# Feed-forward software pipeline: down projection, finish, dequantisation scale and second-bias add moved to later stages, with prologue and tail rewritten around a `needed` helper

A Trainium2 kernel in raw Bass, reviewed for correctness before it was run.

## The reference

~~~python
import numpy as np
import jax
import jax.numpy as jnp
def _softmax(x, axis=-1):
    return jax.nn.softmax(x, axis=axis)
def _gelu(x):
    return jax.nn.gelu(x, approximate=True)
def _silu(x):
    return jax.nn.silu(x)
def _sigmoid(x):
    return jax.nn.sigmoid(x)
def _layernorm(x, axis=-1, eps=1e-05):
    m = jnp.mean(x, axis=axis, keepdims=True)
    v = jnp.var(x, axis=axis, keepdims=True)
    return (x - m) / jnp.sqrt(v + eps)
def _scatter_add(tgt, idx, src, axis=0):
    return tgt.at[idx].add(src)
def _segment_sum(src, seg, n):
    return jax.ops.segment_sum(src, seg, n)
kernel_name = 'mk_xattn_ffn_d1_seqx_r4_c04711'
def setup_inputs(seed: int=0):
    np.random.seed(seed)
    _w = jnp.asarray
    def _rec_inputs():
        import jax
        import jax.numpy as jnp
        _rk = jax.random.key(seed)
        x = -0.0003929 + 0.9999 * jax.random.normal(jax.random.fold_in(_rk, 1), (4, 512, 256), jnp.float32)
        _lenS = 512 - jax.random.randint(jax.random.fold_in(_rk, 7), (4,), 0, max(1, 512 // 4) + 1, jnp.int32)
        _lenS2 = 512 - jax.random.randint(jax.random.fold_in(_rk, 8), (4,), 0, max(1, 512 // 4) + 1, jnp.int32)
        _ctx_1024P = jax.random.normal(jax.random.fold_in(_rk, 11), (4, 16, 256), jnp.float32)
        _ctx_1024c = jax.random.dirichlet(jax.random.fold_in(_rk, 511), 0.3 * jnp.ones((16,), jnp.float32), (4, 512))
        _ctx_1024t = jnp.einsum('bsk,bkd->bsd', _ctx_1024c, _ctx_1024P)
        _ctx_1024t = _ctx_1024t * jax.lax.rsqrt(jnp.mean(jnp.square(_ctx_1024t)) + 1e-12) * 0.953939
        ctx_1024 = 2.81802e-05 + 1.00001 * (_ctx_1024t + 0.3 * jax.random.normal(jax.random.fold_in(_rk, 611), (4, 512, 256), jnp.float32))
        return (x, ctx_1024)
    x, ctx_1024 = _rec_inputs()
    def _L0_xattn_setup():
        import math
        import jax, jax.numpy as jnp
        import numpy as np
        D_MODEL = 256
        N_HEADS = 16
        D_K = D_MODEL // N_HEADS
        def _autocorr_forward(queries, keys, values, Wq, bq, Wk, bk, Wv, bv, Wo, bo):
            B, L, D = queries.shape
            H, dk = (N_HEADS, D_K)
            q = (queries @ Wq.T + bq).reshape(B, L, H, dk)
            k = (keys @ Wk.T + bk).reshape(B, L, H, dk)
            v = (values @ Wv.T + bv).reshape(B, L, H, dk)
            qf = jnp.fft.rfft(q, axis=1)
            kf = jnp.fft.rfft(k, axis=1)
            corr = jnp.fft.irfft(qf * jnp.conj(kf), n=L, axis=1).mean(axis=-1)
            corr = corr.transpose(0, 2, 1)
            topk = min(max(1, int(math.log(L))), L)
            weights, delays = jax.lax.top_k(corr, topk)
            w = jax.nn.softmax(weights, axis=-1)
            idx = (jnp.arange(L)[None, None, None, :] - delays[..., None]) % L
            v_h = v.transpose(0, 2, 1, 3)
            gathered = jnp.take_along_axis(v_h[:, :, None], idx[..., None], axis=3)
            out = (w[..., None, None] * gathered).sum(axis=2)
            out = out.transpose(0, 2, 1, 3).reshape(B, L, D)
            return out @ Wo.T + bo
        key = jax.random.key(seed)
        ks = jax.random.split(key, 12)
        B, L, D = (8, 512, D_MODEL)
        scale = 1.0 / math.sqrt(D)
        inp = {'queries': jax.random.normal(ks[0], (B, L, D), jnp.float32), 'keys': jax.random.normal(ks[1], (B, L, D), jnp.float32), 'values': jax.random.normal(ks[2], (B, L, D), jnp.float32), 'Wq': jax.random.normal(ks[3], (D, D), jnp.float32) * scale, 'bq': jnp.zeros((D,), jnp.float32), 'Wk': jax.random.normal(ks[4], (D, D), jnp.float32) * scale, 'bk': jnp.zeros((D,), jnp.float32), 'Wv': jax.random.normal(ks[5], (D, D), jnp.float32) * scale, 'bv': jnp.zeros((D,), jnp.float32), 'Wo': jax.random.normal(ks[6], (D, D), jnp.float32) * scale, 'bo': jnp.zeros((D,), jnp.float32)}
        return inp
    _L0_xattn_all = _L0_xattn_setup()
    _L0_xattn_in = {k: v for k, v in _L0_xattn_all.items() if k in ('Wq', 'bq', 'Wk', 'bk', 'Wv', 'bv', 'Wo', 'bo')}
    del _L0_xattn_all
    def _L0_ffn_setup():
        import jax, jax.numpy as jnp
        import numpy as np
        EPS = 1e-05
        def rmsnorm(x):
            return x * jax.lax.rsqrt(jnp.mean(x * x, axis=-1, keepdims=True) + EPS)
        def act_quant(x):
            scale = 127.0 / jnp.clip(jnp.max(jnp.abs(x), axis=-1, keepdims=True), 1e-05)
            q = jnp.clip(jnp.round(x * scale), -128.0, 127.0) / scale
            return x + jax.lax.stop_gradient(q - x)
        def weight_quant(w):
            scale = 1.0 / jnp.clip(jnp.mean(jnp.abs(w)), 1e-05)
            q = jnp.clip(jnp.round(w * scale), -1.0, 1.0) / scale
            return w + jax.lax.stop_gradient(q - w)
        def bitlinear(x, w, b):
            xq = act_quant(rmsnorm(x))
            wq = weight_quant(w)
            return jnp.einsum('bsd,fd->bsf', xq, wq) + b
        key = jax.random.key(seed)
        k0, k1, k2 = jax.random.split(key, 3)
        B, S, D, F = (2, 2048, 256, 1024)
        x = jax.random.normal(k0, (B, S, D), dtype=jnp.float32)
        w1 = jax.random.normal(k1, (F, D), dtype=jnp.float32) * (1.0 / np.sqrt(D))
        b1 = jnp.zeros((F,), dtype=jnp.float32)
        w2 = jax.random.normal(k2, (D, F), dtype=jnp.float32) * (1.0 / np.sqrt(F))
        b2 = jnp.zeros((D,), dtype=jnp.float32)
        return {'x': x, 'w1': w1, 'b1': b1, 'w2': w2, 'b2': b2}
    _L0_ffn_all = _L0_ffn_setup()
    _L0_ffn_in = {k: v for k, v in _L0_ffn_all.items() if k in ('w1', 'b1', 'w2', 'b2')}
    del _L0_ffn_all
    return {'x': x, 'ctx_1024': ctx_1024, 'L0_xattn_Wq': _L0_xattn_in['Wq'], 'L0_xattn_bq': _L0_xattn_in['bq'], 'L0_xattn_Wk': _L0_xattn_in['Wk'], 'L0_xattn_bk': _L0_xattn_in['bk'], 'L0_xattn_Wv': _L0_xattn_in['Wv'], 'L0_xattn_bv': _L0_xattn_in['bv'], 'L0_xattn_Wo': _L0_xattn_in['Wo'], 'L0_xattn_bo': _L0_xattn_in['bo'], 'L0_ffn_w1': _L0_ffn_in['w1'], 'L0_ffn_b1': _L0_ffn_in['b1'], 'L0_ffn_w2': _L0_ffn_in['w2'], 'L0_ffn_b2': _L0_ffn_in['b2']}
def reference(x, ctx_1024, L0_xattn_Wq, L0_xattn_bq, L0_xattn_Wk, L0_xattn_bk, L0_xattn_Wv, L0_xattn_bv, L0_xattn_Wo, L0_xattn_bo, L0_ffn_w1, L0_ffn_b1, L0_ffn_w2, L0_ffn_b2):
    import jax
    import jax.numpy as jnp
    def _L0_xattn_ref(queries, keys, values, Wq, bq, Wk, bk, Wv, bv, Wo, bo):
        import math
        import jax, jax.numpy as jnp
        import numpy as np
        D_MODEL = 256
        N_HEADS = 16
        D_K = D_MODEL // N_HEADS
        def _autocorr_forward(queries, keys, values, Wq, bq, Wk, bk, Wv, bv, Wo, bo):
            B, L, D = queries.shape
            H, dk = (N_HEADS, D_K)
            q = (queries @ Wq.T + bq).reshape(B, L, H, dk)
            k = (keys @ Wk.T + bk).reshape(B, L, H, dk)
            v = (values @ Wv.T + bv).reshape(B, L, H, dk)
            qf = jnp.fft.rfft(q, axis=1)
            kf = jnp.fft.rfft(k, axis=1)
            corr = jnp.fft.irfft(qf * jnp.conj(kf), n=L, axis=1).mean(axis=-1)
            corr = corr.transpose(0, 2, 1)
            topk = min(max(1, int(math.log(L))), L)
            weights, delays = jax.lax.top_k(corr, topk)
            w = jax.nn.softmax(weights, axis=-1)
            idx = (jnp.arange(L)[None, None, None, :] - delays[..., None]) % L
            v_h = v.transpose(0, 2, 1, 3)
            gathered = jnp.take_along_axis(v_h[:, :, None], idx[..., None], axis=3)
            out = (w[..., None, None] * gathered).sum(axis=2)
            out = out.transpose(0, 2, 1, 3).reshape(B, L, D)
            return out @ Wo.T + bo
        return _autocorr_forward(queries, keys, values, Wq, bq, Wk, bk, Wv, bv, Wo, bo)
    def _L0_ffn_ref(x, w1, b1, w2, b2):
        import jax, jax.numpy as jnp
        import numpy as np
        EPS = 1e-05
        def rmsnorm(x):
            return x * jax.lax.rsqrt(jnp.mean(x * x, axis=-1, keepdims=True) + EPS)
        def act_quant(x):
            scale = 127.0 / jnp.clip(jnp.max(jnp.abs(x), axis=-1, keepdims=True), 1e-05)
            q = jnp.clip(jnp.round(x * scale), -128.0, 127.0) / scale
            return x + jax.lax.stop_gradient(q - x)
        def weight_quant(w):
            scale = 1.0 / jnp.clip(jnp.mean(jnp.abs(w)), 1e-05)
            q = jnp.clip(jnp.round(w * scale), -1.0, 1.0) / scale
            return w + jax.lax.stop_gradient(q - w)
        def bitlinear(x, w, b):
            xq = act_quant(rmsnorm(x))
            wq = weight_quant(w)
            return jnp.einsum('bsd,fd->bsf', xq, wq) + b
        h = bitlinear(x, w1, b1)
        h = jax.nn.gelu(h, approximate=False)
        return bitlinear(h, w2, b2)
    x = x + _L0_xattn_ref(_layernorm(x, axis=-1), ctx_1024, ctx_1024, L0_xattn_Wq, L0_xattn_bq, L0_xattn_Wk, L0_xattn_bk, L0_xattn_Wv, L0_xattn_bv, L0_xattn_Wo, L0_xattn_bo)
    x = x + _L0_ffn_ref(_layernorm(x, axis=-1), L0_ffn_w1, L0_ffn_b1, L0_ffn_w2, L0_ffn_b2)
    return x
_drawn_inputs = setup_inputs
def setup_inputs(seed=0):
    import zlib
    import numpy as np
    out = dict(_drawn_inputs(seed))
    spreads = {'L0_xattn_bq': (0.0, 0.1),
     'L0_xattn_bk': (0.0, 0.1),
     'L0_xattn_bv': (0.0, 0.1),
     'L0_xattn_bo': (0.0, 0.1),
     'L0_ffn_b1': (0.0, 0.1),
     'L0_ffn_b2': (0.0, 0.1)}
    factors = {}
    for name, (base, spread) in spreads.items():
        noise = np.random.default_rng([zlib.crc32(name.encode()), seed]).standard_normal(out[name].shape)
        drawn = base * np.exp(spread * noise) if base else spread * noise
        out[name] = jnp.asarray(drawn.astype(out[name].dtype))
    for name, factor in factors.items():
        out[name] = (out[name] * factor).astype(out[name].dtype)
    return out
~~~

## The kernel before

This version passed the check below.

Parts that the change does not touch are left out, as marked.

~~~python
from contextlib import ExitStack
import numpy as np
import concourse.bass as bass
import concourse.mybir as mybir
F32 = mybir.dt.float32
BF16 = mybir.dt.bfloat16
I16 = mybir.dt.int16
I32 = mybir.dt.int32
ALU = mybir.AluOpType
ACT = mybir.ActivationFunctionType
AX = mybir.AxisListType
P = 128
NB, L, D = 4, 512, 256
H, DK = 16, 16
FF = 1024
NA = L // P
NC = D // P
NK = FF // P
TOPK = 6
NG = 2
GR = NB // NG * H
RE_E, IM_E, RE_O, IM_O = range(4)
NPART = 6
EPS = 1e-5
ABSENT = -3.0e38
SLOT = {0: 0, 3: 1, 2: 2, 1: 3}
def dft_constants():
# ... lines 28 to 32 left out
    def cos(f, n):
        return np.cos(theta * (np.multiply.outer(f, n) % L))
    def sin(f, n):
        return np.sin(theta * (np.multiply.outer(f, n) % L))
    im0 = -sin(t, even[:64])
    im0[:, 0] = np.cos(np.pi * t)
# ... lines 39 to 44 left out
    def im_even(n):
        rows = -c_even * sin(even, n)
        rows[0] = np.cos(np.pi * n) / L
        return rows
    to_corr = np.stack([c_even * cos(even, tau), im_even(tau), c * cos(odd, tau), -c * sin(odd, tau)], axis=1) / DK
    sign = np.where(np.arange(P) < 64, 1.0, -1.0)[:, None]
# ... lines 51 to 55 left out
    parts = np.stack([-np.isin(k, (1, 2, 4)).astype(float), -(k == 2).astype(float)], axis=1)
    return [np.ascontiguousarray(a, dtype=np.float32) for a in (forward, to_corr, to_out, np.eye(P), parts)]
def build(nc, x, ctx, wq_t, wkv_t, wo_t, bq, bkv, bo, w1_t, b1, w2_t, b2, c_forward, c_corr, c_out, c_eye, c_parts, out):
    es = ExitStack()
    with es:
        def sb(name, shape, dt=F32):
            return es.enter_context(nc.sbuf_tensor(name, shape, dt))
        def sem(name):
            return es.enter_context(nc.semaphore(name))
# ... lines 65 to 154 left out
        hscale = sb("hscale", [P, NA])
        hdeq = sb("hdeq", [P, NA])
        hround = c_f[:].rearrange("p c n -> p (c n)").bitcast(I16).rearrange("p (k n) -> p k n", k=2)
        hq = kv_f[:, 0, 0:2, :].rearrange("p t n -> p (t n)").bitcast(BF16).rearrange("p (k n) -> p k n", k=2)
        hq_t = kv_f[:, 0, 2:4, :].rearrange("p t n -> p (t n)").bitcast(BF16).rearrange("p (k c r) -> p k c r", k=2, c=NK)
        wsum = sb("wsum", [P, 2])
        wtot = sb("wtot", [P, 2])
        wmean = sb("wmean", [P, 2])
        wscale = sb("wscale", [P, 2])
        wdeq = sb("wdeq", [P, 2])
        half_neg = sb("half_neg", [P, NA])
        one_neg = sb("one_neg", [P, NA])
        eps = sb("eps", [P, 1])
        eps1 = sb("eps1", [P, NA])
        eps2 = sb("eps2", [P, NA])
        c127 = sb("c127", [P, NA])
        ones = sb("ones", [P, NA, 3])
        warm = sb("warm", [P, 1])
        psum = es.enter_context(nc.psum_tensor("psum", [P, 8, L], F32))
        def bank(i):
            return psum[:, i, :]
        K_BANKS, Q_BANKS, A_BANKS = 0, 4, 6
        I_BANKS, O_BANKS, X_BANKS = 6, 2, 4
        M_BANKS = (A_BANKS, 0)
        H_BANKS, Y_BANKS, T_BANKS = 0, 4, 6
        def tile(m, j, back):
            return m - (back - j + NA - 1) // NA, (j - back) % NA, m * NA + (j - back)
        def t_bank(i):
            return bank(T_BANKS + i).bitcast(BF16)
        def x_bank(i):
            return bank(X_BANKS + i).bitcast(BF16)
        def rows(g):
            return slice(g * GR, (g + 1) * GR)
        s = {}
        for name in ("c_fwd_in", "wq_in", "wkv_in", "bias_in", "late_in", "b1_in", "b1_step", "b1_made", "s_full_made", "s_hi_made", "s_part_made", "s_mid_made", "aug_made", "w1_in", "w2_in", "x_in0", "x_in1", "x_in2", "x_in3", "c_in0", "c_in1", "c_in2", "c_in3",
                     "consts", "stats_made", "mv_made", "rstd_t", "rstd_made", "xn_made", "x_sum_made", "xs_made",
                     "c_sum_made", "cs_made", "spec_done", "spec_copied", "q_done", "kv_done", "kv_copied",
                     "bkv_made", "kv_biased", "q_biased", "prod_made", "prod_used", "res_made",
                     "wabs_made", "wtot_made", "wmean_made", "wdeq_made", "wscale_made", "w_step", "w_quantised",
                     "cross_a", "cross_made", "corr_done", "corr_copied", "max_made", "neg_made", "sent_made",
                     "rest_made", "exp_made", "mask_made", "gsum_made", "grec_made", "g_made", "g_t_done", "g_t_copied",
                     "g_sum_made", "gs_made", "g_f_done", "g_f_copied", "g_ready",
                     "m_ab", "out_re_made", "m_cd", "out_im_made", "at_done", "pm_copied", "at_used",
                     "stats2_made", "mv2_made", "xc_made", "xmax_made", "xv_made", "xve_made", "xr_made", "xraw_made", "xm_made", "xinv_made", "xscale_made", "xround", "xq_made", "b2_added",
                     "xt_done", "xt_copied", "h_done", "hid_made", "hss_made", "hmax_made", "hms_made", "hr_made", "hr127_made", "hm_made", "hinv_made", "hdeq_made",
                     "hscale_made", "hround", "hq_made", "ht_done", "ht_copied", "y_done", "y_made",
                     "stored"):
            s[name] = sem(name)
        x_v = x.rearrange("b (a p) d -> p b a d", p=P)
        ctx_v = ctx.rearrange("b (a p) d -> p b a d", p=P)
        out_v = out.rearrange("b (a p) d -> p b a d", p=P)
        def by_heads(ap):
            return ap.rearrange("p f (h d) -> p f h d", d=DK)
        block = es.enter_context(nc.Block())
        @block.sync
        def _(sp):
# ... lines 211 to 231 left out
            for n in (2, 3):
                sp.wait_ge(s["cs_made"], n - 1)
                sp.dma_start(ctx_in[:, n % 2], ctx_v[:, n]).then_inc(s[f"c_in{n}"], 16)
            with sp.Fori(0, NB) as m:
                for j in range(NA):
                    sp.wait_ge(s["y_made"], m * NA + (j + 1))
                    sp.dma_start(out_v[:, m, j], res[:, m, j]).then_inc(s["stored"], 16)
            sp.wait_ge(s["stored"], 16 * NA * NB)
        LATE = 5 * 16
        @block.tensor
        def _(pe):
            def spectrum(dst, even, odd, c, done):
                cols = slice(c * P, (c + 1) * P)
                parts = dst.rearrange("q (k f) -> q k f", k=4)
                pe.matmul(parts[:, 0:2, 0:64], even[:, 0, cols], forward[:, 0:128].rearrange("p (k f) -> p k f", k=2),
                          start=True, stop=False)
                pe.matmul(parts[:, 0:2, 64:128], even[:, 1, cols], forward[:, 128:256].rearrange("p (k f) -> p k f", k=2),
                          start=False, stop=False)
                pe.matmul(dst[:, 256:512], odd[:, 0, cols], forward[:, 256:512], start=False, stop=False)
                pe.matmul(dst[:, 256:512], odd[:, 1, cols], forward[:, 512:768], start=False, stop=True).then_inc(done, 1)
            pe.wait_ge(s["c_fwd_in"], 16)
            def transform(n, between=None):
                for k in range(2):
                    even, odd, made = ((c_even, c_odd, s["cs_made"]), (x_even, x_odd, s["xs_made"]))[k]
                    pe.wait_ge(made, n + 1)
                    for c in range(NC):
                        if n or k:
                            pe.wait_ge(s["spec_copied"], n * 4 + (2 * k + c - 1))
                        if (n, k) == (3, 0):
# ... lines 261 to 310 left out
            def spectrum_g(g):
# ... lines 312 to 314 left out
                for part in range(2):
                    pe.matmul(gf[0:64, part, :], forward[:, part * 64:(part + 1) * 64], g_even[:, 0, r], start=True, stop=True)
                    pe.matmul(gf[64:128, part, :], forward[:, 128 + part * 64:128 + (part + 1) * 64], g_even[:, 1, r], start=True, stop=True)
                for part in range(2):
                    pe.matmul(gf[:, 2 + part, :], forward[:, 256 + part * P:256 + (part + 1) * P], g_odd[:, 0, r], start=True, stop=False)
                    mm = pe.matmul(gf[:, 2 + part, :], forward[:, 512 + part * P:512 + (part + 1) * P], g_odd[:, 1, r], start=False, stop=True)
                mm.then_inc(s["g_f_done"], 1)
            transform(0)
# ... lines 323 to 339 left out
            def project(n, half):
# ... lines 341 to 347 left out
                mm.then_inc(s["at_done"], 1)
            def turn_x(n):
                pe.wait_ge(s["aug_made"], n + 1)
                pe.wait_ge(s["xq_made"], n + 1)
                if n:
                    pe.wait_ge(s["xt_copied"], n * 2)
                t = x_bank(0).rearrange("p (a c r) -> p a c r", a=NA, c=NC)
                for a in range(NA):
                    for c in range(NC):
                        pe.transpose(t[:, a, c, :], xq[:, a, c * P:(c + 1) * P], eye16[:])
                for a in range(NA):
                    mm = pe.transpose(x_bank(1)[0:NPART, a * P:(a + 1) * P], aug[:, a, :], eye16[:])
                mm.then_inc(s["xt_done"], 1)
            inverse(0, 0)
            inverse(0, 1)
            correlate(1)
            project(0, 0)
            project(0, 1)
            inverse(1, 0)
            inverse(1, 1)
            turn_g(1)
            spectrum_g(1)
            project(1, 0)
            project(1, 1)
            pe.wait_ge(s["consts"], 3)
            for n in (2, 3):
                inverse(n, 0)
                inverse(n, 1)
                turn_x(n - 2)
                project(n, 0)
                project(n, 1)
            def up(m, j, first=False):
                _, _, t = tile(m, j, 0)
                if j == 0:
                    pe.wait_ge(s["xt_copied"], m * 2 + 2)
                if not first or j >= 2:
                    pe.wait_ge(s["hid_made"], t - 1)
                for half in range(2):
                    cols = slice(half * L, (half + 1) * L)
                    dst = bank(H_BANKS + 2 * (j % 2) + half)
                    for c in range(NC):
                        pe.matmul(dst, xq_t[:, m, j, c, :], w1q[:, c, cols], start=(c == 0), stop=False)
                    mm = pe.matmul(dst, aug_t[:, m, j, :], b1_rows[:, cols], start=False, stop=True)
                mm.then_inc(s["h_done"], 1)
            def turn_h(m, j, first=False):
                m, j, t = tile(m, j, 2)
                pe.wait_ge(s["hq_made"], t + 1)
                if not first or j >= 2:
                    pe.wait_ge(s["ht_copied"], t - 1)
                for k in range(NK):
                    mm = pe.transpose(t_bank(j % 2)[:, k * P:(k + 1) * P], hq[:, j % 2, k * P:(k + 1) * P], eye16[:])
                mm.then_inc(s["ht_done"], 1)
            def down(m, j):
                m, j, t = tile(m, j, 3)
                pe.wait_ge(s["ht_copied"], t + 1)
                for k in range(NK):
                    mm = pe.matmul(psum[:, Y_BANKS + j % 2, 0:D], hq_t[:, j % 2, k, :], w2q[:, k, :],
                                   start=(k == 0), stop=(k == NK - 1))
                mm.then_inc(s["y_done"], 1)
            pe.wait_ge(s["w_quantised"], 2)
            pe.wait_ge(s["b1_made"], 1)
            pe.wait_ge(s["at_used"], 4 * NB)
            up(0, 0, True)
            up(0, 1, True)
            turn_x(2)
            up(0, 2, True)
            turn_h(0, 2, True)
            up(0, 3, True)
            pe.wait_ge(s["xt_copied"], 2 * NB - 2)
            down(0, 3)
            turn_h(0, 3, True)
            for j in range(NA):
                up(1, j)
                if j == 0:
                    pe.wait_ge(s["y_made"], 1)
                    turn_x(3)
                    pe.wait_ge(s["xt_copied"], 2 * NB)
                down(1, j)
                turn_h(1, j)
            with pe.Fori(2, NB) as m:
                for j in range(NA):
                    up(m, j)
                    down(m, j)
                    turn_h(m, j)
            down(NB, 0)
            turn_h(NB, 0)
            down(NB, 1)
            turn_h(NB, 1)
            down(NB, 2)
        @block.scalar
        def _(act):
            def copy_spectra(n, k):
                for c in range(NC):
                    act.wait_ge(s["spec_done"], n * 4 + (2 * k + c + 1))
                    act.copy((c_f, x_f)[k][:, c, :], bank(A_BANKS + c)).then_inc(s["spec_copied"], 1)
            def copy_kv(n, ft):
                act.wait_ge(s["kv_done"], n * 4 + (ft + 1))
                act.copy(kv_f[:, n, ft, :], bank(K_BANKS + ft)).then_inc(s["kv_copied"], 1)
            def exponents(g):
                act.wait_ge(s["neg_made"], g + 1)
                act.wait_ge(s["corr_copied"], g + 1)
                act.activation(expd[:], corr[:, 0:L], ACT.Exp, bias=neg_top[:, 0:1]).then_inc(s["exp_made"], 1)
            def copy_g(g):
                act.wait_ge(s["g_t_done"], g + 1)
                act.copy(g_t[:, :, rows(g)], psum[:, M_BANKS[g] + 1, 0:NA * GR].rearrange("p (a n) -> p a n", a=NA)).then_inc(s["g_t_copied"], 1)
            act.wait_ge(s["consts"], 1)
            act.activation(warm[:], half_neg[:, 0:1], ACT.Exp)
            for n in range(NB):
                copy_spectra(n, 0)
                if n:
                    copy_spectra(n, 1)
                for ft in range(4):
                    copy_kv(n, ft)
                if n == 0:
                    copy_spectra(n, 1)
                if n == 2:
                    exponents(0)
                    copy_g(0)
            def inverse_copy(n, c):
                act.wait_ge(s["at_done"], n * 4 + (c + 1))
                act.copy(pm[:, c], psum[:, I_BANKS + c, 0:2 * P]).then_inc(s["pm_copied"], 1)
            def centre(n):
                act.wait_ge(s["mv2_made"], n + 1)
                if n:
                    act.wait_ge(s["xround"], n)
                for a in range(NA):
                    ins = act.activation(xc[:, a, :], res[:, n, a, :], ACT.Identity, bias=mv[:, a, 0:1], scale=-1.0)
                ins.then_inc(s["xc_made"], 1)
            def copy_x(n):
                act.wait_ge(s["xt_done"], n + 1)
                act.copy(aug_t[:, n].rearrange("k a r -> k (a r)").bitcast(I32), x_bank(1)[0:NPART, 0:NA * P].bitcast(I32)).then_inc(s["xt_copied"], 1)
                act.copy(xq_t[:, n].rearrange("p a c r -> p (a c r)").bitcast(I32), x_bank(0).bitcast(I32)).then_inc(s["xt_copied"], 1)
            inverse_copy(0, 0)
            inverse_copy(0, 1)
            exponents(1)
            act.activation(warm[:], half_neg[:, 0:1], ACT.Gelu)
            inverse_copy(1, 0)
            inverse_copy(1, 1)
            copy_g(1)
            centre(0)
            for n in (2, 3):
                inverse_copy(n, 0)
                inverse_copy(n, 1)
                centre(n - 1)
                copy_x(n - 2)
            def gelu(m, j, first=False):
                _, _, t = tile(m, j, 0)
                act.wait_ge(s["h_done"], t + 1)
                if not first:
                    act.wait_ge(s["hq_made"], t - 3)
                hb = psum[:, H_BANKS + 2 * (j % 2):H_BANKS + 2 * (j % 2) + 2, :].rearrange("p k n -> p (k n)")
                act.activation(hid[j], hb, ACT.Gelu, scale=xdeq[:, m, j:j + 1]).then_inc(s["hid_made"], 1)
            def square(m, j):
                _, _, t = tile(m, j, 0)
                act.wait_ge(s["hid_made"], t + 1)
                act.activation(hsquare, hid[j], ACT.Square, scale=FF ** -0.5, accum_out=hss[:, j:j + 1]).then_inc(s["hss_made"], 1)
            def copy_h(m, j, first=False):
                m, j, t = tile(m, j, 2)
                act.wait_ge(s["ht_done"], t + 1)
                if not first:
                    act.wait_ge(s["y_done"], t - 1)
                act.copy(hq_t[:, j % 2].rearrange("p k r -> p (k r)").bitcast(I32), t_bank(j % 2).bitcast(I32)).then_inc(s["ht_copied"], 1)
            gelu(0, 0, True)
            square(0, 0)
            gelu(0, 1, True)
            square(0, 1)
            copy_x(2)
            for j in (2, 3):
                gelu(0, j, True)
                copy_h(0, j, True)
                square(0, j)
            for j in range(NA):
                gelu(1, j)
                if j == 0:
                    copy_x(3)
                copy_h(1, j)
                square(1, j)
            with act.Fori(2, NB) as m:
                for j in range(NA):
                    gelu(m, j)
                    copy_h(m, j)
                    square(m, j)
            copy_h(NB, 0)
            copy_h(NB, 1)
        @block.vector
        def _(dve):
            def normalise(n):
                for a in range(NA):
                    ins = dve.bn_stats(stats[:, a, :], res[:, n, a, :])
                ins.then_inc(s["stats_made"], 1)
                dve.wait_ge(s["stats_made"], n + 1)
                for a in range(NA):
                    ins = dve.bn_aggr(mv[:, a, :], stats[:, a, :])
                ins.then_inc(s["mv_made"], 1)
                dve.wait_ge(s["rstd_made"], n + 1)
                for a in range(NA):
                    ins = dve.tensor_scalar(xn[:, a, :], res[:, n, a, :], mv[:, a, 0:1], rstd[:, a:a + 1], ALU.subtract, ALU.mult)
                ins.then_inc(s["xn_made"], 1)
            def combine_x(n):
                dve.wait_ge(s["xn_made"], n + 1)
                dve.tensor_tensor(x_sum[:], xn[:, 0:2, :], xn[:, 2:4, :], ALU.add).then_inc(s["x_sum_made"], 1)
                if n:
                    dve.wait_ge(s["spec_done"], n * 4)
                dve.tensor_tensor(x_odd[:], xn[:, 0:2, :], xn[:, 2:4, :], ALU.subtract)
                dve.wait_ge(s["x_sum_made"], n + 1)
                dve.tensor_tensor(x_even[:, 0, :], x_sum[:, 0, :], x_sum[:, 1, :], ALU.add)
                dve.tensor_tensor(x_even[:, 1, :], x_sum[:, 0, :], x_sum[:, 1, :], ALU.subtract).then_inc(s["xs_made"], 1)
            def multiply(n):
                for fam in range(2):
                    q = psum[:, Q_BANKS + fam, :].rearrange("p (k d) -> p k d", k=2)
                    k_re, k_im = kv_f[:, n, 2 * fam, 0:D], kv_f[:, n, 2 * fam + 1, 0:D]
# ... lines 559 to 579 left out
            def sum_weights():
                for k, (w, arrived) in enumerate(((w1f, s["w1_in"]), (w2f, s["w2_in"]))):
                    dve.wait_ge(arrived, 16)
                    dve.tensor_reduce(wsum[:, k:k + 1], w[:], AX.X, ALU.add, apply_absolute_value=True).then_inc(s["wabs_made"], 1)
            def quantise_weights():
                dve.wait_ge(s["wtot_made"], 1)
# ... lines 586 to 655 left out
            def g_of(g, n):
                return g[:, :, bass.ds(n * H, H)].unsqueeze(3).broadcast_to([P, 2, H, DK])
            def v_of(n, part):
                return by_heads(kv_f[:, n, part:part + 3:2, D:2 * D])
            def out_re_products(n):
                if n % (NB // NG) == 0:
# ... lines 662 to 694 left out
            def row_max(n):
                dve.wait_ge(s["xc_made"], n + 1)
                dve.tensor_reduce(xmax[:], xc[:], AX.X, ALU.max, apply_absolute_value=True).then_inc(s["xmax_made"], 1)
            def x_raw(n):
                dve.wait_ge(s["xmax_made"], n + 1)
# ... lines 700 to 710 left out
            def x_scale(n):
                dve.wait_ge(s["xinv_made"], n + 1)
                dve.scalar_tensor_tensor(xscale[:], xinv[:], -127.0, xr[:], ALU.mult, ALU.mult).then_inc(s["xscale_made"], 1)
            def quantise_x(n):
                dve.wait_ge(s["xscale_made"], n + 1)
                if n:
# ... lines 717 to 783 left out
            inverse_out(1, 1)
            copy_g_spectrum(1)
            out_re_products(2)
            out_re(2)
            row_max(0)
            residual(1)
            quantise_x(0)
            mean_var2(1)
            for n in (2, 3):
                inverse_out(n, 0)
                inverse_out(n, 1)
                if n + 1 < NB:
                    out_re_products(n + 1)
                row_max(n - 1)
                if n + 1 < NB:
                    out_re(n + 1)
                residual(n)
                quantise_x(n - 1)
                mean_var2(n)
            def hidden_max(m, j):
                _, _, t = tile(m, j, 0)
                dve.wait_ge(s["hid_made"], t + 1)
                dve.tensor_reduce(hmax[:, j:j + 1], hid[j], AX.X, ALU.max, apply_absolute_value=True).then_inc(s["hmax_made"], 1)
            def quantise_h(m, j):
                m, j, t = tile(m, j, 1)
                dve.wait_ge(s["hscale_made"], t + 1)
                dve.tensor_scalar(hround[:, j % 2, :], hid[j], hscale[:, j:j + 1], None, ALU.mult).then_inc(s["hround"], 1)
            def whole_h(m, j, first=False):
                m, j, t = tile(m, j, 1)
                dve.wait_ge(s["hround"], t + 1)
                if not first or j >= 2:
                    dve.wait_ge(s["ht_done"], t - 1)
                dve.tensor_copy(hq[:, j % 2, :], hround[:, j % 2, :]).then_inc(s["hq_made"], 1)
            def finish(m, j):
                m, j, t = tile(m, j, 3)
                dve.wait_ge(s["y_done"], t + 1)
                dve.wait_ge(s["hdeq_made"], t + 1)
                dve.wait_ge(s["b2_added"], t + 1)
                dve.scalar_tensor_tensor(res[:, m, j, :], psum[:, Y_BANKS + j % 2, 0:D], hdeq[:, j:j + 1],
                                         res[:, m, j, :], ALU.mult, ALU.add).then_inc(s["y_made"], 1)
            hidden_max(0, 0)
            dve.wait_ge(s["mv2_made"], NB)
            for a in range(NA):
                ins = dve.tensor_scalar(xc[:, a, :], res[:, NB - 1, a, :], mv[:, a, 0:1], -1.0, ALU.subtract, ALU.mult)
            ins.then_inc(s["xc_made"], 1)
            hidden_max(0, 1)
            quantise_h(0, 1)
            whole_h(0, 1, True)
            row_max(NB - 1)
            x_raw(NB - 1)
            hidden_max(0, 2)
            x_clip(NB - 1)
            quantise_h(0, 2)
            x_inverse(NB - 1)
            whole_h(0, 2, True)
            x_scale(NB - 1)
            hidden_max(0, 3)
            quantise_h(0, 3)
            finish(0, 3)
            whole_h(0, 3, True)
            quantise_x(NB - 1)
            with dve.Fori(1, NB) as m:
                for j in range(NA):
                    hidden_max(m, j)
                    quantise_h(m, j)
                    finish(m, j)
                    whole_h(m, j)
            quantise_h(NB, 0)
            finish(NB, 0)
            whole_h(NB, 0)
            finish(NB, 1)
            finish(NB, 2)
        @block.gpsimd
        def _(pool):
            def layer_rstd(n):
                pool.wait_ge(s["mv_made"], n + 1)
                pool.tensor_scalar(var_all[:], mv[:, :, 1], 1.0, EPS, ALU.mult, ALU.add).then_inc(s["rstd_t"], 1)
                pool.wait_ge(s["rstd_t"], n + 1)
                pool.tensor_tensor(rstd[:], var_all[:], half_neg[:], ALU.pow).then_inc(s["rstd_made"], 1)
            def combine(n, p):
                pool.tensor_tensor(c_sum[:], ctx_in[:, p, 0:2, :], ctx_in[:, p, 2:4, :], ALU.add).then_inc(s["c_sum_made"], 1)
                if n:
                    pool.wait_ge(s["spec_done"], n * 4 - 2)
                pool.tensor_tensor(c_odd[:], ctx_in[:, p, 0:2, :], ctx_in[:, p, 2:4, :], ALU.subtract)
                pool.wait_ge(s["c_sum_made"], n + 1)
                pool.tensor_tensor(c_even[:, 0, :], c_sum[:, 0, :], c_sum[:, 1, :], ALU.add)
                pool.tensor_tensor(c_even[:, 1, :], c_sum[:, 0, :], c_sum[:, 1, :], ALU.subtract).then_inc(s["cs_made"], 1)
            def bias_kv(n):
                pool.wait_ge(s["kv_copied"], n * 4 + 1)
                row = kv_f[0:1, n, RE_E, :]
                pool.tensor_tensor(row, row, bkv_dc[:], ALU.add).then_inc(s["kv_biased"], 1)
            def bias_res(n):
                pool.wait_ge(s["xn_made"], n + 1)
                pool.tensor_tensor(res[:, n], res[:, n], bo_all[:].unsqueeze(1).broadcast_to([P, NA, D]), ALU.add).then_inc(s["res_made"], 1)
            pool.wait_ge(s["consts"], 1)
            layer_rstd(0)
            for n in range(NB):
                if n + 1 < NB:
                    layer_rstd(n + 1)
                if n == 0:
                    pool.wait_ge(s["bkv_made"], 1)
                bias_kv(n)
                if n + 1 < NB:
                    pool.wait_ge(s[f"c_in{n + 1}"], 16)
                    combine(n + 1, (n + 1) % 2)
                if n == 0:
                    pool.wait_ge(s["wabs_made"], 2)
                    pool.partition_all_reduce(wtot[:], wsum[:], P, bass.bass_isa.ReduceOp.add).then_inc(s["wtot_made"], 1)
                bias_res(n)
            def g_of(g, n):
                return g[:, :, bass.ds(n * H, H)].unsqueeze(3).broadcast_to([P, 2, H, DK])
            def v_of(n, part):
                return by_heads(kv_f[:, n, part:part + 3:2, D:2 * D])
            def out_im_products(n):
                if n % (NB // NG) == 0:
                    pool.wait_ge(s["g_ready"], n // (NB // NG) * 3 + 3)
                if n:
                    pool.wait_ge(s["out_im_made"], n)
                pool.tensor_tensor(by_heads(m_c[:]), v_of(n, 1), g_of(g_rx, n), ALU.mult)
                pool.tensor_tensor(by_heads(m_d[:]), v_of(n, 0), g_of(g_im, n), ALU.mult).then_inc(s["m_cd"], 1)
            def out_im(n):
                pool.wait_ge(s["m_cd"], n + 1)
                if n:
                    pool.wait_ge(s["at_done"], n * 4 - 2)
                pool.tensor_tensor(out_f[:, :, 1, :], m_c[:], m_d[:], ALU.add).then_inc(s["out_im_made"], 1)
            def h_math(m, j, first=False):
                p = slice(j, j + 1)
                _, _, t = tile(m, j, 0)
                pool.wait_ge(s["hss_made"], t + 1)
                pool.tensor_tensor(hms[:, p], hss[:, p], eps[:, 0:1], ALU.add).then_inc(s["hms_made"], 1)
                pool.wait_ge(s["hms_made"], t + 1)
                pool.tensor_tensor(hr[:, p], hms[:, p], half_neg[:, 0:1], ALU.pow).then_inc(s["hr_made"], 1)
                pool.wait_ge(s["hmax_made"], t + 1)
                pool.wait_ge(s["hr_made"], t + 1)
                pool.tensor_tensor(hr127[:, p], hr[:, p], c127[:, 0:1], ALU.mult).then_inc(s["hr127_made"], 1)
                pool.tensor_scalar(hm[:, p], hmax[:, p], hr[:, p], 1e-5, ALU.mult, ALU.max).then_inc(s["hm_made"], 1)
                pool.wait_ge(s["hm_made"], t + 1)
                pool.tensor_tensor(hinv[:, p], hm[:, p], one_neg[:, 0:1], ALU.pow).then_inc(s["hinv_made"], 1)
                pool.wait_ge(s["hr127_made"], t + 1)
                pool.wait_ge(s["hinv_made"], t + 1)
                pool.tensor_tensor(hscale[:, p], hinv[:, p], hr127[:, p], ALU.mult).then_inc(s["hscale_made"], 1)
                if not first:
                    pool.wait_ge(s["y_made"], t - 3)
                pool.tensor_tensor(hdeq[:, p], hm[:, p], wdeq[:, 1:2], ALU.mult).then_inc(s["hdeq_made"], 1)
            def x_rms(n):
                pool.wait_ge(s["mv2_made"], n + 1)
                pool.tensor_tensor(xv[:], mv[:, :, 1], eps1[:], ALU.mult).then_inc(s["xv_made"], 1)
                pool.wait_ge(s["xv_made"], n + 1)
                pool.tensor_tensor(xve[:], xv[:], eps2[:], ALU.add).then_inc(s["xve_made"], 1)
                pool.wait_ge(s["xve_made"], n + 1)
                if n:
                    pool.wait_ge(s["xscale_made"], n)
                pool.tensor_tensor(xr[:], xve[:], half_neg[:], ALU.pow).then_inc(s["xr_made"], 1)
            def aug_parts(n):
                pool.wait_ge(s["xinv_made"], n + 1)
                pool.tensor_tensor(s_full[:], xinv[:], winv[:].broadcast_to([P, NA]), ALU.mult).then_inc(s["s_full_made"], 1)
                if n:
                    pool.wait_ge(s["xt_done"], n)
                pool.wait_ge(s["s_full_made"], n + 1)
                pool.tensor_tensor(aug[:, :, 0:3], s_full[:].unsqueeze(2).broadcast_to([P, NA, 3]), ones[:], ALU.mult).then_inc(s["s_hi_made"], 1)
                pool.wait_ge(s["s_hi_made"], n + 1)
                pool.tensor_tensor(s_part[:], s_full[:], aug[:, :, 0], ALU.subtract).then_inc(s["s_part_made"], 1)
                pool.wait_ge(s["s_part_made"], n + 1)
                pool.tensor_tensor(aug[:, :, 3:5], s_part[:].unsqueeze(2).broadcast_to([P, NA, 2]), ones[:, :, 0:2], ALU.mult).then_inc(s["s_mid_made"], 1)
                pool.wait_ge(s["s_mid_made"], n + 1)
                pool.tensor_tensor(aug[:, :, 5], s_part[:], aug[:, :, 3], ALU.subtract).then_inc(s["aug_made"], 1)
            def add_b2(m, j):
                if j == 0:
                    pool.wait_ge(s["xc_made"], m + 1)
                pool.tensor_tensor(res[:, m, j, :], res[:, m, j, :], b2_all[:], ALU.add).then_inc(s["b2_added"], 1)
            pool.wait_ge(s["late_in"], LATE)
            pool.wait_ge(s["w_quantised"], 2)
            for n in (0, 1):
                out_im_products(n)
                out_im(n)
            x_rms(0)
            out_im_products(2)
            out_im(2)
            aug_parts(0)
            out_im_products(3)
            x_rms(1)
            out_im(3)
            aug_parts(1)
            x_rms(2)
            aug_parts(2)
            h_math(0, 0, True)
            x_rms(3)
            add_b2(0, 0)
            h_math(0, 1, True)
            add_b2(0, 1)
            aug_parts(3)
            for j in range(2, NA):
                h_math(0, j, True)
                add_b2(0, j)
            with pool.Fori(1, NB) as m:
                for j in range(NA):
                    h_math(m, j)
                    add_b2(m, j)
def kernel(**inputs):
    import concourse.bacc as bacc
    from concourse.bass_utils import run_bass_kernel_spmd
    def given(name):
        return np.ascontiguousarray(inputs[name])
    def turned(name):
        return np.ascontiguousarray(np.asarray(inputs[name]).T)
    forward, to_corr, to_out, eye, parts = dft_constants()
    arrays = {
        "x": given("x"),
        "ctx": given("ctx_1024"),
        "wq_t": turned("L0_xattn_Wq"),
        "wkv_t": np.concatenate([turned("L0_xattn_Wk"), turned("L0_xattn_Wv")], axis=1),
        "wo_t": turned("L0_xattn_Wo"),
        "bq": given("L0_xattn_bq"),
        "bkv": np.concatenate([given("L0_xattn_bk"), given("L0_xattn_bv")]),
        "bo": given("L0_xattn_bo"),
        "w1_t": turned("L0_ffn_w1"),
        "b1": given("L0_ffn_b1"),
        "w2_t": turned("L0_ffn_w2"),
        "b2": given("L0_ffn_b2"),
        "c_forward": forward,
        "c_corr": to_corr,
        "c_out": to_out,
        "c_eye": eye,
        "c_parts": parts,
    }
    nc = bacc.Bacc("TRN2", target_bir_lowering=False, num_devices=1)
    args = [nc.dram_tensor(f"in_{k}", a.shape, mybir.dt.from_np(a.dtype), kind="ExternalInput").ap() for k, a in arrays.items()]
    out = nc.dram_tensor("out", (NB, L, D), F32, kind="ExternalOutput").ap()
    build(nc, *args, out)
    r = run_bass_kernel_spmd(nc, [{f"in_{k}": a for k, a in arrays.items()}], core_ids=[0])
    return r.results[0]["out"]
~~~

## The change

The feed-forward pipeline is deepened so that each engine meets its inputs already made. `copy_h` moves to three tiles behind `up`. `down` and `finish` move to four behind, and the new `h_deq` and `add_b2` run two behind. The `first` flags are replaced by `needed(count)`, which drops a wait whose count is not positive, so the prologue can be written as the same loop body as the steady state. With no `down` before `turn_x(3)`, the X and Y uses of banks 4 and 5 no longer interleave, and two of the waits that kept them apart are removed.

~~~diff
--- before.py
+++ after.py
@@ -178,8 +178,10 @@
         M_BANKS = (A_BANKS, 0)
         H_BANKS, Y_BANKS, T_BANKS = 0, 4, 6
         def tile(m, j, back):
             return m - (back - j + NA - 1) // NA, (j - back) % NA, m * NA + (j - back)
+        def needed(count):
+            return not isinstance(count, int) or count > 0
         def t_bank(i):
             return bank(T_BANKS + i).bitcast(BF16)
         def x_bank(i):
             return bank(X_BANKS + i).bitcast(BF16)
@@ -375,66 +377,60 @@
                 inverse(n, 1)
                 turn_x(n - 2)
                 project(n, 0)
                 project(n, 1)
-            def up(m, j, first=False):
+            def up(m, j):
                 _, _, t = tile(m, j, 0)
                 if j == 0:
                     pe.wait_ge(s["xt_copied"], m * 2 + 2)
-                if not first or j >= 2:
+                if needed(t - 1):
                     pe.wait_ge(s["hid_made"], t - 1)
                 for half in range(2):
                     cols = slice(half * L, (half + 1) * L)
                     dst = bank(H_BANKS + 2 * (j % 2) + half)
                     for c in range(NC):
                         pe.matmul(dst, xq_t[:, m, j, c, :], w1q[:, c, cols], start=(c == 0), stop=False)
                     mm = pe.matmul(dst, aug_t[:, m, j, :], b1_rows[:, cols], start=False, stop=True)
                 mm.then_inc(s["h_done"], 1)
-            def turn_h(m, j, first=False):
+            def turn_h(m, j):
                 m, j, t = tile(m, j, 2)
                 pe.wait_ge(s["hq_made"], t + 1)
-                if not first or j >= 2:
+                if needed(t - 1):
                     pe.wait_ge(s["ht_copied"], t - 1)
                 for k in range(NK):
                     mm = pe.transpose(t_bank(j % 2)[:, k * P:(k + 1) * P], hq[:, j % 2, k * P:(k + 1) * P], eye16[:])
                 mm.then_inc(s["ht_done"], 1)
             def down(m, j):
-                m, j, t = tile(m, j, 3)
+                m, j, t = tile(m, j, 4)
                 pe.wait_ge(s["ht_copied"], t + 1)
                 for k in range(NK):
                     mm = pe.matmul(psum[:, Y_BANKS + j % 2, 0:D], hq_t[:, j % 2, k, :], w2q[:, k, :],
                                    start=(k == 0), stop=(k == NK - 1))
                 mm.then_inc(s["y_done"], 1)
             pe.wait_ge(s["w_quantised"], 2)
             pe.wait_ge(s["b1_made"], 1)
             pe.wait_ge(s["at_used"], 4 * NB)
-            up(0, 0, True)
-            up(0, 1, True)
-            turn_x(2)
-            up(0, 2, True)
-            turn_h(0, 2, True)
-            up(0, 3, True)
-            pe.wait_ge(s["xt_copied"], 2 * NB - 2)
-            down(0, 3)
-            turn_h(0, 3, True)
-            for j in range(NA):
-                up(1, j)
-                if j == 0:
-                    pe.wait_ge(s["y_made"], 1)
-                    turn_x(3)
-                    pe.wait_ge(s["xt_copied"], 2 * NB)
-                down(1, j)
-                turn_h(1, j)
+            for m in (0, 1):
+                for j in range(NA):
+                    up(m, j)
+                    if (m, j) == (0, 1):
+                        turn_x(2)
+                    if (m, j) == (1, 0):
+                        turn_x(3)
+                        pe.wait_ge(s["xt_copied"], 2 * NB)
+                    if m:
+                        down(m, j)
+                    if m or j >= 2:
+                        turn_h(m, j)
             with pe.Fori(2, NB) as m:
                 for j in range(NA):
                     up(m, j)
                     down(m, j)
                     turn_h(m, j)
-            down(NB, 0)
-            turn_h(NB, 0)
-            down(NB, 1)
-            turn_h(NB, 1)
-            down(NB, 2)
+            for j in range(NA):
+                down(NB, j)
+                if j < 2:
+                    turn_h(NB, j)
         @block.scalar
         def _(act):
             def copy_spectra(n, k):
                 for c in range(NC):
@@ -489,47 +485,42 @@
                 inverse_copy(n, 0)
                 inverse_copy(n, 1)
                 centre(n - 1)
                 copy_x(n - 2)
-            def gelu(m, j, first=False):
+            def gelu(m, j):
                 _, _, t = tile(m, j, 0)
                 act.wait_ge(s["h_done"], t + 1)
-                if not first:
+                if needed(t - 3):
                     act.wait_ge(s["hq_made"], t - 3)
                 hb = psum[:, H_BANKS + 2 * (j % 2):H_BANKS + 2 * (j % 2) + 2, :].rearrange("p k n -> p (k n)")
                 act.activation(hid[j], hb, ACT.Gelu, scale=xdeq[:, m, j:j + 1]).then_inc(s["hid_made"], 1)
             def square(m, j):
                 _, _, t = tile(m, j, 0)
                 act.wait_ge(s["hid_made"], t + 1)
                 act.activation(hsquare, hid[j], ACT.Square, scale=FF ** -0.5, accum_out=hss[:, j:j + 1]).then_inc(s["hss_made"], 1)
-            def copy_h(m, j, first=False):
-                m, j, t = tile(m, j, 2)
+            def copy_h(m, j):
+                m, j, t = tile(m, j, 3)
                 act.wait_ge(s["ht_done"], t + 1)
-                if not first:
+                if needed(t - 1):
                     act.wait_ge(s["y_done"], t - 1)
                 act.copy(hq_t[:, j % 2].rearrange("p k r -> p (k r)").bitcast(I32), t_bank(j % 2).bitcast(I32)).then_inc(s["ht_copied"], 1)
-            gelu(0, 0, True)
-            square(0, 0)
-            gelu(0, 1, True)
-            square(0, 1)
-            copy_x(2)
-            for j in (2, 3):
-                gelu(0, j, True)
-                copy_h(0, j, True)
-                square(0, j)
-            for j in range(NA):
-                gelu(1, j)
-                if j == 0:
-                    copy_x(3)
-                copy_h(1, j)
-                square(1, j)
+            for m in (0, 1):
+                for j in range(NA):
+                    gelu(m, j)
+                    if (m, j) == (1, 0):
+                        copy_x(3)
+                    if m or j == 3:
+                        copy_h(m, j)
+                    square(m, j)
+                    if (m, j) == (0, 1):
+                        copy_x(2)
             with act.Fori(2, NB) as m:
                 for j in range(NA):
                     gelu(m, j)
                     copy_h(m, j)
                     square(m, j)
-            copy_h(NB, 0)
-            copy_h(NB, 1)
+            for j in range(3):
+                copy_h(NB, j)
         @block.vector
         def _(dve):
             def normalise(n):
                 for a in range(NA):
@@ -807,16 +798,16 @@
             def quantise_h(m, j):
                 m, j, t = tile(m, j, 1)
                 dve.wait_ge(s["hscale_made"], t + 1)
                 dve.tensor_scalar(hround[:, j % 2, :], hid[j], hscale[:, j:j + 1], None, ALU.mult).then_inc(s["hround"], 1)
-            def whole_h(m, j, first=False):
+            def whole_h(m, j):
                 m, j, t = tile(m, j, 1)
                 dve.wait_ge(s["hround"], t + 1)
-                if not first or j >= 2:
+                if needed(t - 1):
                     dve.wait_ge(s["ht_done"], t - 1)
                 dve.tensor_copy(hq[:, j % 2, :], hround[:, j % 2, :]).then_inc(s["hq_made"], 1)
             def finish(m, j):
-                m, j, t = tile(m, j, 3)
+                m, j, t = tile(m, j, 4)
                 dve.wait_ge(s["y_done"], t + 1)
                 dve.wait_ge(s["hdeq_made"], t + 1)
                 dve.wait_ge(s["b2_added"], t + 1)
                 dve.scalar_tensor_tensor(res[:, m, j, :], psum[:, Y_BANKS + j % 2, 0:D], hdeq[:, j:j + 1],
@@ -827,33 +818,33 @@
                 ins = dve.tensor_scalar(xc[:, a, :], res[:, NB - 1, a, :], mv[:, a, 0:1], -1.0, ALU.subtract, ALU.mult)
             ins.then_inc(s["xc_made"], 1)
             hidden_max(0, 1)
             quantise_h(0, 1)
-            whole_h(0, 1, True)
+            whole_h(0, 1)
             row_max(NB - 1)
             x_raw(NB - 1)
             hidden_max(0, 2)
             x_clip(NB - 1)
             quantise_h(0, 2)
             x_inverse(NB - 1)
-            whole_h(0, 2, True)
+            whole_h(0, 2)
             x_scale(NB - 1)
+            quantise_x(NB - 1)
             hidden_max(0, 3)
             quantise_h(0, 3)
-            finish(0, 3)
-            whole_h(0, 3, True)
-            quantise_x(NB - 1)
+            whole_h(0, 3)
             with dve.Fori(1, NB) as m:
                 for j in range(NA):
+                    finish(m, j)
                     hidden_max(m, j)
                     quantise_h(m, j)
-                    finish(m, j)
                     whole_h(m, j)
+            finish(NB, 0)
             quantise_h(NB, 0)
-            finish(NB, 0)
             whole_h(NB, 0)
             finish(NB, 1)
             finish(NB, 2)
+            finish(NB, 3)
         @block.gpsimd
         def _(pool):
             def layer_rstd(n):
                 pool.wait_ge(s["mv_made"], n + 1)
@@ -905,9 +896,9 @@
                 pool.wait_ge(s["m_cd"], n + 1)
                 if n:
                     pool.wait_ge(s["at_done"], n * 4 - 2)
                 pool.tensor_tensor(out_f[:, :, 1, :], m_c[:], m_d[:], ALU.add).then_inc(s["out_im_made"], 1)
-            def h_math(m, j, first=False):
+            def h_math(m, j):
                 p = slice(j, j + 1)
                 _, _, t = tile(m, j, 0)
                 pool.wait_ge(s["hss_made"], t + 1)
                 pool.tensor_tensor(hms[:, p], hss[:, p], eps[:, 0:1], ALU.add).then_inc(s["hms_made"], 1)
@@ -921,10 +912,13 @@
                 pool.tensor_tensor(hinv[:, p], hm[:, p], one_neg[:, 0:1], ALU.pow).then_inc(s["hinv_made"], 1)
                 pool.wait_ge(s["hr127_made"], t + 1)
                 pool.wait_ge(s["hinv_made"], t + 1)
                 pool.tensor_tensor(hscale[:, p], hinv[:, p], hr127[:, p], ALU.mult).then_inc(s["hscale_made"], 1)
-                if not first:
+            def h_deq(m, j):
+                m, j, t = tile(m, j, 2)
+                if needed(t - 3):
                     pool.wait_ge(s["y_made"], t - 3)
+                p = slice(j, j + 1)
                 pool.tensor_tensor(hdeq[:, p], hm[:, p], wdeq[:, 1:2], ALU.mult).then_inc(s["hdeq_made"], 1)
             def x_rms(n):
                 pool.wait_ge(s["mv2_made"], n + 1)
                 pool.tensor_tensor(xv[:], mv[:, :, 1], eps1[:], ALU.mult).then_inc(s["xv_made"], 1)
@@ -947,8 +941,9 @@
                 pool.tensor_tensor(aug[:, :, 3:5], s_part[:].unsqueeze(2).broadcast_to([P, NA, 2]), ones[:, :, 0:2], ALU.mult).then_inc(s["s_mid_made"], 1)
                 pool.wait_ge(s["s_mid_made"], n + 1)
                 pool.tensor_tensor(aug[:, :, 5], s_part[:], aug[:, :, 3], ALU.subtract).then_inc(s["aug_made"], 1)
             def add_b2(m, j):
+                m, j, _ = tile(m, j, 2)
                 if j == 0:
                     pool.wait_ge(s["xc_made"], m + 1)
                 pool.tensor_tensor(res[:, m, j, :], res[:, m, j, :], b2_all[:], ALU.add).then_inc(s["b2_added"], 1)
             pool.wait_ge(s["late_in"], LATE)
@@ -965,21 +960,28 @@
             out_im(3)
             aug_parts(1)
             x_rms(2)
             aug_parts(2)
-            h_math(0, 0, True)
+            h_math(0, 0)
             x_rms(3)
-            add_b2(0, 0)
-            h_math(0, 1, True)
-            add_b2(0, 1)
+            h_math(0, 1)
             aug_parts(3)
-            for j in range(2, NA):
-                h_math(0, j, True)
+            for j in (2, 3):
+                h_math(0, j)
+                h_deq(0, j)
                 add_b2(0, j)
-            with pool.Fori(1, NB) as m:
+            for j in range(NA):
+                h_math(1, j)
+                h_deq(1, j)
+                add_b2(1, j)
+            with pool.Fori(2, NB) as m:
                 for j in range(NA):
                     h_math(m, j)
+                    h_deq(m, j)
                     add_b2(m, j)
+            for j in range(2):
+                h_deq(NB, j)
+                add_b2(NB, j)
 def kernel(**inputs):
     import concourse.bacc as bacc
     from concourse.bass_utils import run_bass_kernel_spmd
     def given(name):
~~~

## The check

The check is the build for the chip, then a run in the instruction-level simulator with its race detector on. The run must end, and the outputs must be finite and agree with the reference within bounds. The ways it can end:

A. it passes
B. a data race: two accesses to the same memory (SBUF, PSUM or DRAM) that nothing orders, a PSUM bank conflict among them
C. a semaphore race: a wait that different increments can meet, or an increment or clear that is not ordered with a wait and can change what the wait sees
D. deadlock or hang: instructions wait on each other for ever, whether the build finds the cycle, the simulator stops, or the run times out
E. NaN or inf turns up in an output or on the way
F. wrong values: finite, but they differ from the reference by more than the check allows
G. a read of memory that was never written or still holds another tile's data, or an access out of bounds
H. the build refuses the kernel: no space, an operand or instruction that the hardware rules do not allow, or a check of the builder such as low-precision accumulation
I. the chip stops the program with an error

## The review, before the run

**Stage arithmetic.** `tile(m, j, 4)` gives `(m-1, j, 4m+j-4)`, and backs 2 and 3 also resolve correctly.
- `down` and `finish` cover tiles 0..15 (m = 1..4).
- `turn_h` covers 0,1 / 2..13 / 14,15.
- `copy_h` covers 0 / 1..12 / 13,14,15.
- `h_deq` and `add_b2` cover 0,1 / 2..13 / 14,15.

Every counter ends at 16. Inside `Fori` the count is an expression, so `needed` keeps the wait. For integers it drops only counts ≤ 0.

**Deadlock.**
- `turn_x(3)` needs `aug_made` 4, `xq_made` 4 and `xt_copied` 6. All three depend only on PE work up to `up(0,2)`.
- `copy_x(3)` follows `gelu(1,0)`, which needs `up(1,0)`, issued before `turn_x(3)`.
- `finish(1,0)` needs `y_done` 1, `hdeq_made` 1 and `b2_added` 1; Pool makes the last two at (0,2).
- In steady state Pool trip t waits for `y_made` t-5, made at DVE trip t-2.

No cycle was found.

**Banks 4 and 5, X against Y.** The first `down` follows `pe.wait_ge(s["xt_copied"], 2 * NB)`, so dropping the `y_made` 1 wait is safe.

**SBUF reuse.**
- `hid[j]`: `gelu` waits for `hq_made` t-3. Safe.
- `hq`: `whole_h` waits for `ht_done` t-1. Safe.
- `hq_t`: `copy_h` waits for `y_done` t-1, so `down` t-2 has read it. Safe.
- `hm`: read by `h_deq` two trips later, rewritten after four, all on Pool, with `hm_made` already waited. Safe.
- `hdeq`: rewritten after `y_made` t-3. Safe.
- `res`: `add_b2` still waits for `xc_made` of its own m, and `finish` for `b2_added`. Safe.
- `quantise_x(NB - 1)` moves earlier, but `hidden_max(0, 2)` already puts DVE after `turn_x(2)`. Safe.

**H and T banks.** `up` waits for `hid_made` t-1 and `turn_h` for `ht_copied` t-1. Safe.

**Y banks.** `down` writes `psum[:, Y_BANKS + j % 2, 0:D]`, so `down` u needs `finish` u-2 to have read the bank. `down` has no `y_made` wait. The order comes only indirectly: the preceding `turn_h` waits for `hq_made`, and DVE program order puts a `finish` before that `whole_h`.

In steady state at trip t, `down` is tile t-4 and needs `finish` t-6. The preceding `turn_h` is tile t-3 and waits for `whole_h` t-3, which ran at DVE trip t-2 after `finish` t-6. This holds with no margin.

The tail, tile by tile:
- PE: `down` 12, `turn_h` 14, `down` 13, `turn_h` 15, `down` 14, `down` 15.
- DVE: `finish` 12, `quantise_h` 15, `whole_h` 15, `finish` 13, `finish` 14, `finish` 15.

`down` 14 needs `finish` 12. `turn_h` 15 waits for `hq_made` 16, and `whole_h` 15 follows `finish` 12, so this is ordered.

`down` 15 writes bank 5 and needs `finish` 13. Its only wait is `ht_copied` 16. That comes from `copy_h(NB, 2)`, which waits for `ht_done` 16 and `y_done` 14, both PE increments. The last DVE event PE knows of is `whole_h` 15, and `finish(NB, 1)` is issued after it. The readers of `y_made` are the sync queue and Pool, and neither leads back to PE here.

Nothing therefore orders the DVE read of bank 5 in `finish(NB, 1)` against the PE write in `down(NB, 3)`. The old tail had `finish(NB, 0)` (tile 13) before `whole_h` 15, which covered its last `down`. The deeper pipeline leaves one extra `down` with no `turn_h` ahead of it.

In time, eight transposes and an ACT copy lie between the two, so the values would probably be right. A detector that follows semaphore order still sees an unordered pair. By the Trainium skill's PSUM page, a TensorE write and a VectorE read of one bank and quadrant at once is a collision.

**Numerics and build.** The arithmetic of each tile is unchanged, and no new operand form appears.

**Least trusted place:** the last `down(NB, j)` in the PE tail against `finish(NB, 1)`.

Chances: A 13%, B 80%, C 1%, D 3%, E 0.5%, F 1%, G 0.5%, H 0.5%, I 0.5%.

Forecast: B

## The result

The version failed with a data race.

~~~text
PsumBankConflict: PSUM bank conflict (core 0): PE WRITE(psum) and the earlier DVE READ(psum) both use PSUM bank 5, partitions 0-31, and nothing orders them: the earlier instruction is DVE instruction #352 and engine PE is only synchronized with DVE instructions through #351. Two engines may not access one 2048-byte PSUM bank within the same 32-partition quadrant at the same time, reads included and whether or not their bytes overlap (here partitions 0-127 on DVE and 0-127 on PE): the bank is one single-ported RAM per partition and the hardware does not arbitrate. On trn2 the NEFF runs to completion and NRT reports TRAINIUM_NC_ERROR_TYPE_PSUM_COLLISION (NRT_EXEC_COMPLETED_WITH_ERR, code 1004), a colliding read can return corrupted data and a colliding Activation or DVE write is mostly dropped; measured for every pairing of a PE write, an Activation read or write and a DVE read or write in one block, clean across quadrants and across banks. Order the two with a semaphore wait, or put them on different banks. (neuron-cc's scheduler fences such pairs, in a pass concourse does not run; Tile serializes the accesses to each PSUM bank.)
Prior Instruction I-1798 : DVE TensorScalarPtr wait:S[b2_added]>=14 out=[dt.float32@res_set+3328:[[4096, 128], [1, 256]]] in=[dt.float32@psum_set+2560:[[4096, 128], [1, 256]], dt.float32@hdeq_set+1:[[4, 128], [1, 1]], dt.float32@res_set+3328:[[4096, 128], [1, 256]]] op0=AluOpType.mult reverse0=False op1=AluOpType.add reverse1=False apply_transpose=False is_tensor_scalar_addr=False is_scalar_tensor_tensor=True is_tensor_tensor_scan=False negate_second_output=False  update:S[y_made]++1
Current Instruction I-921 :  PE Matmult wait:S[ht_copied]>=16 out=[dt.float32@psum_set+2560:[[4096, 128], [1, 256]]] in=[dt.bfloat16@w2q_set:[[2048, 128], [1, 256]], dt.bfloat16@kv_f_set+3072:[[16384, 128], [1, 128]]] start_tensor_calc=True stop_tensor_calc=False tile_size=(128, 128) tile_position=(0, 0) 
~~~

## The repair

A later version passed the same check. Against the failing version:

~~~diff
--- before.py
+++ after.py
@@ -421,18 +421,20 @@
                         down(m, j)
                     if m or j >= 2:
                         turn_h(m, j)
             with pe.Fori(2, NB) as m:
                 for j in range(NA):
                     up(m, j)
                     down(m, j)
                     turn_h(m, j)
             for j in range(NA):
+                if j == NA - 1:
+                    pe.wait_ge(s["y_made"], NB * NA - 2)
                 down(NB, j)
                 if j < 2:
                     turn_h(NB, j)
         @block.scalar
         def _(act):
             def copy_spectra(n, k):
                 for c in range(NC):
                     act.wait_ge(s["spec_done"], n * 4 + (2 * k + c + 1))
                     act.copy((c_f, x_f)[k][:, c, :], bank(A_BANKS + c)).then_inc(s["spec_copied"], 1)
~~~

## Why

**The fault.** `down` and `finish` share two Y banks, `psum[:, Y_BANKS + j % 2, 0:D]`. `down` of tile u may therefore write only after `finish` of tile u-2 has read. In the failing version `down` waits only for `ht_copied`, and no line in it names `y_made`. The bank is protected indirectly: an earlier `turn_h` waits for `hq_made`, and DVE program order places the needed `finish` before that `whole_h`.

**Tile numbers at the end.** The change moved `down` and `finish` from back 3 to back 4.
- `down(NB, 3)`: `tile(4, 3, 4)` gives tile 15, bank 4 + 3 % 2 = 5, wait `ht_copied` 16.
- `finish(NB, 1)`: `tile(4, 1, 4)` gives tile 13, bank 5, wait `b2_added` 14.
- `turn_h(NB, 1)`: tile 15, wait `hq_made` 16. It is the last PE instruction group that waits for DVE.
- `whole_h(NB, 0)`: tile 15, the sixteenth `hq_made`.

The DVE tail runs `finish(NB, 0)` (tile 12), `quantise_h(NB, 0)`, `whole_h(NB, 0)`, `finish(NB, 1)` (tile 13), and then two more. `hq_made` 16 therefore vouches for `finish` up to tile 12 only. That covers `down(NB, 2)`, tile 14, but not `down(NB, 3)`. The wait `ht_copied` 16 adds no later DVE event: `copy_h(NB, 2)` waits only for PE increments (`ht_done` 16 and `y_done` 14), and ACT's last wait on DVE before it is `hq_made` 12, in the last `gelu`.

**The message.** It fits this in every operand. The DVE read has `wait:S[b2_added]>=14`, `psum_set+2560` (5 × 512, bank 5), `hdeq_set+1` (j = 1) and `res_set+3328` (3 × 1024 + 256, m = 3, j = 1). The PE write has `wait:S[ht_copied]>=16` and `psum_set+2560`. The tool says PE is synchronised "with DVE instructions through #351", one short of the read at #352. This agrees with `whole_h(NB, 0)` standing directly before `finish(NB, 1)`.

**Why the earlier version passed.** With back 3, `finish(NB, 0)` was tile 13 and stood before `whole_h(NB, 0)`. The same `hq_made` 16 then covered the last `down`, also tile 15. The deeper stage pushed the tile 13 `finish` behind the last `whole_h`, and the indirect order was lost for one tile. The loop body kept it: `down` at trip t follows a `turn_h` that waits for the `whole_h` of trip t-2, which stands after `finish` of tile t-6.

**The repair.** It is one wait under one condition:

`if j == NA - 1:`
`pe.wait_ge(s["y_made"], NB * NA - 2)`

The count is 14. In the printed code only `finish` increments `y_made`, in tile order, so the fourteenth increment belongs to tile 13. `down(NB, 3)` now starts after that read has completed. This is a real ordering edge between the reader and the next writer of the bank, so it cures the fault and does not merely silence the check.

It cannot close a cycle. `finish` of tile 13 needs `y_done` 14 from `down(NB, 1)`, which PE has already issued, and `hdeq_made` and `b2_added` from Pool work that does not depend on the last `down`. The shown repair contains nothing else, and the later version passed.

**Not settled.** The message does not say whether the two accesses overlapped in simulated time, and the failing version's output values are not shown. Adding an explicit `y_made` wait to every `down` would remove the reliance on indirect order; not run.

## On a chip

Possibly: by the Trainium skill's PSUM page, a TensorE write and a VectorE read of one bank and quadrant at the same time raise a collision error and the read mostly returns wrong data; by the code, a late `finish(NB, 1)` could also read tile 15's sums in place of tile 13's. Eight transposes, `down(NB, 2)` and an ACT copy stand between, so an actual overlap may be rare, and no chip run is shown.

## The review in hindsight

The review named the exact pair and the right letter. The deciding step was to list the PE and DVE tails by tile number and ask, for each `down`, which DVE event PE already knew: "The last DVE event PE knows of is `whole_h` 15, and `finish(NB, 1)` is issued after it." It also ruled out a way round by checking that `ht_copied` 16 rests on PE increments only and that no wait on `y_made` leads back to PE at that point.

Doing the steady state first helped. Finding that the order there "holds with no margin" pointed to the tail, where the alternation of `down` and `turn_h` stops.

One small omission: its timing remark counts eight transposes and an ACT copy between the two accesses, but `down(NB, 2)` lies there as well. The forecast did not rest on that remark.

## What to carry to other kernels

When a pipeline stage is moved deeper, recheck every buffer whose reuse is ordered only through another engine's program order, because moving the stage moves the reader relative to the event the writer waits for. Work out the drain tile by tile: a loop body can be ordered while the last trip, which has lost a neighbouring wait, is not. For a double-buffered PSUM bank, make sure the writer of tile u has waited, directly or through a chain that can be named, for the reader of tile u-2.
